# A change to a kernel

A Trainium2 kernel in Tile for eight cores. Each change is traced through the code before it is run; then its result is given, and at the end why.

## The inputs

From the reference program:

~~~python
kernel_name = 'mk_adaln_d1_jaxref_r4_faec64'
~~~

The reference program's inputs, by name, type and shape, before any split over the cores:

~~~text
L0_attn_x: bfloat16 [4, 1024, 1024]
L0_attn_wq_w: bfloat16 [1024, 1024]
L0_attn_wq_b: bfloat16 [1024]
L0_attn_wk_w: bfloat16 [1024, 256]
L0_attn_wk_b: bfloat16 [256]
L0_attn_wv_w: bfloat16 [1024, 256]
L0_attn_wv_b: bfloat16 [256]
L0_attn_wo_w: bfloat16 [1024, 1024]
L0_attn_wo_b: bfloat16 [1024]
L0_ffn_router_w: bfloat16 [4, 1024]
L0_ffn_A: bfloat16 [4, 16, 1024]
L0_ffn_B: bfloat16 [4, 1024, 16]
L0_c: bfloat16 [4, 1024]
L0_wmod: bfloat16 [1024, 6144]
~~~

## The kernel

This version passes the check below. Lines that stand in the diff are not repeated here, as marked.

~~~python
import contextlib
import math
import numpy as np
import concourse.bass as bass
import concourse.tile as tile
from concourse import mybir
from concourse.libnrt import PhysicalAddress, get_dma_mask_from_physical, logical_to_physical_core_id
F32 = mybir.dt.float32
F16 = mybir.dt.float16
BF16 = mybir.dt.bfloat16
ALU = mybir.AluOpType
AF = mybir.ActivationFunctionType
AX = mybir.AxisListType
PSUM = bass.MemoryType.PSUM
EXP_SHIFT = -72.0
CHUNKS = [(0, 256), (256, 128), (384, 128)]
ENGINES_SAME, ENGINES_CROSS = 16, 8
SYNC_DEP = mybir.DependencyInfo(mybir.DependencyClass.Sync, mybir.DependencyReason.DATA)
def input_shard_spec():
    return {"L0_attn_x": (("core_a", "core_b"), "hbm", None)}
def _peer(arm, rank):
    phys = logical_to_physical_core_id(arm.logical - arm.logical % 8 + rank, arm.node_id_4)
    me = int(arm) % 128
    pa = PhysicalAddress.from_phys(phys, node_id=arm.node_id_4)
    mask = get_dma_mask_from_physical(me, phys)
# ... lines 26 to 51 stand in the diff
    wq, wk, wv, wo = (ins["L0_attn_w%s_w" % k] for k in "qkvo")
    bq, bk, bv, bo = (ins["L0_attn_w%s_b" % k] for k in "qkvo")
    router, A, B = ins["L0_ffn_router_w"], ins["L0_ffn_A"], ins["L0_ffn_B"]
    out = outs[0][:, :, :].rearrange("b s d -> (b s) d")
    groups = [list(range(8))]
    pool_only = [mybir.EngineType.Pool]
    in_order = {mybir.EngineType.PE, mybir.EngineType.Activation, mybir.EngineType.DVE}
    pid = nc.partition_id()
    batch = pid // 2
    def after(inst, *earlier):
        for e in earlier:
            tc.add_manual_dep(inst.ins, e.ins.name, SYNC_DEP, reason="keeps the DMA queues free for the exchange")
    with (
        tc.sbuf_pool(name="cst", bufs=1) as cst,
        tc.sbuf_pool(name="wrk", bufs=2) as wrk,
        tc.sbuf_pool(name="ppool", bufs=10) as ppool,
        tc.tile_pool(name="psS", bufs=3, space=PSUM) as psS,
        tc.tile_pool(name="psO", bufs=1, space=PSUM) as psO,
        tc.tile_pool(name="psM", bufs=1, space=PSUM) as psM,
        tc.tile_pool(name="dram", bufs=1, space=bass.MemoryType.DRAM) as dram,
        contextlib.ExitStack() as stack,
    ):
        nc.scalar.preload_act_table_set("natural_log_exp_and_others")
        csb = cst.tile([32, 128], BF16, name="csb")
        nc.sync.dma_start(csb[:], cin[:, :].rearrange("b (c p) -> (b c) p", p=128))
        ident_d = nc.inline_tensor(np.eye(128, dtype=np.float32))
        identf = cst.tile([128, 128], F32, name="identf")
        nc.scalar.dma_start(identf[:], ident_d[:])
        xs = cst.tile([128, 4, 1024], BF16, name="xs")
        xrows = x[0].rearrange("(t p) d -> p t d", p=128)
        wmA = cst.tile([128, 8, 256], BF16, name="wmA")
        wmB = cst.tile([128, 8, 512], BF16, name="wmB")
        wmv = wmod[:, :].rearrange("(c p) n -> p c n", p=128)
        for t in range(2):
            nc.sync.dma_start(xs[:, t], xrows[:, t])
        nc.sync.dma_start(wmA[:], wmv[:, :, bass.ds(pid * 256, 256)])
        for t in range(2, 4):
            nc.sync.dma_start(xs[:, t], xrows[:, t])
        wks = cst.tile([128, 8, 256], BF16, name="wks")
# ... lines 91 to 109 stand in the diff
        V = [[cst.tile([128, 4, 4, 33], F16, name="V%d%d" % (k, i)) for i in range(2)] for k in range(2)]
        land = dram.tile([3, 8, 128, 1024], BF16, name="land")
        last = cst.tile([128, 2, 8, 512], BF16, name="last")
        cc = stack.enter_context(tc.collective(
            replica_groups=groups, sems=11,
# ... lines 115 to 131 stand in the diff
            mps = psM.tile([128, nb, 4], F32, tag="m", name="mps")
            for c in range(8):
                for j in range(nb):
                    nc.tensor.matmul(
# ... lines 136 to 219 stand in the diff
                for c in range(8):
                    nc.tensor.matmul(
# ... lines 222 to 242 stand in the diff
            wov = wo[:, :].rearrange("(cc j f d) n -> j d cc f n", cc=2, j=4, f=4)
            for j in range(4):
                for i in range(2):
                    after(nc.sync.dma_start(wos[32 * j : 32 * j + 32, 4 * i : 4 * i + 4], wov[j, :, i]), evacs["v1"])
            after(nc.sync.dma_start(arows[0:64, :], A[:, :, :].rearrange("e r d -> (e r) d")), evacs["v1"])
# ... lines 248 to 256 stand in the diff
        ARM = cst.tile([128, 8, 68], F16, name="ARM")
        abias = cst.tile([128, 68], F32, name="abias")
        bg = cst.tile([128, 8, 64], F16, name="bg")
        BG = cst.tile([64, 1024], F16, name="BG")
        gah = cst.tile([128, 8], F16, name="gah")
# ... lines 262 to 271 stand in the diff
                nc.vector.tensor_scalar_add(sgn[:], sgn[:], -1.0)
                nc.vector.tensor_mul(g_, g_, sgn[:])
# ... lines 274 to 291 stand in the diff
                for k in range(4):
                    c = hf * 4 + k
                    nc.tensor.transpose(ps[:, k], arows[:, c * 128 : (c + 1) * 128], identb[0:68, 0:68])
                nc.vector.tensor_copy(ART[:, hf * 4 : hf * 4 + 4], ps[:])
# ... lines 296 to 400 stand in the diff
                cols = slice(nh * 512, (nh + 1) * 512)
# ... lines 402 to 443 stand in the diff
            top = wrk.tile([128, 8], F32, name="top", tag="top")
# ... lines 445 to 452 stand in the diff
                gt[:].rearrange("p e o -> p (e o)"), ml[:, 64:68], top[:, 1:2], ex[:], ALU.is_ge, ALU.mult, accum_out=gs[:]
            )
            nc.vector.reciprocal(gs[:], gs[:])
            mg = wrk.tile([128, 4, 16], F16, name="mg", tag="mg")
# ... lines 457 to 468 stand in the diff
                nc.tensor.matmul(ps[:], mgT[:], BG[:, cols], start=True, stop=True)
# ... lines 470 to 476 stand in the diff
        def send(t, nh):
            cols = slice(0, 1024) if nh is None else slice(nh * 512, (nh + 1) * 512)
            sem = s_y[t + (nh or 0)]
            whole = land[t] if nh is None else last[:, nh]
            for arm in tc.SwitchCoreId(pool_only):
                rank = arm.logical % 8
                if rank == 0:
                    cc.wait_inc(sem, 3 * ENGINES_SAME + 4 * ENGINES_CROSS, acquire=[whole])
                else:
                    to, n = _peer(arm, 0)
                    assert n == (ENGINES_SAME if rank < 4 else ENGINES_CROSS)
                    dst = land[t, rank] if nh is None else last[:, nh, rank]
                    cc.remote_dma(dst, ysb[:, t, cols], remote_sem=sem, **to)
            with tc.If(pid == 0):
                nc.sync.dma_start(ov[t, :, 0, cols], ysb[:, t, cols])
                if nh is None:
                    nc.sync.dma_start(ov[t, :, 1:8], land[t, 1:8].rearrange("r p d -> p r d"))
                else:
                    nc.sync.dma_start(ov[t, :, 1:4, cols], last[:, nh, 1:4])
# ... lines 496 to 516 stand in the diff
~~~

## The check

Each version is built for the chip and then run in the instruction-level simulator with its race detector on. The run must end, and the outputs must be finite and agree with the reference within bounds. A version can fail by a data race, a semaphore race, a deadlock, NaN or inf, wrong values, a read of memory that it has not written, or a refusal by the build. The simulator fills memory that was never written with NaN and refuses most reads of bytes that still belong to an earlier tile. Tile gives a tile its slot at its first write; tiles of one tag take their slots in the order in which the code first writes them, while other ready work may be reordered; a deadlock over slots is found when the kernel is built. The race detector takes semaphore waits and drains, with what follows from them, as order. Queue order serves between TensorE's matmuls and transposes, except in the row-tile case below; on another engine it does not order a compute instruction's write after an earlier compute instruction's read, whatever the distance. It also counts as data races, when nothing orders them, two engines on one PSUM bank and 32-partition quadrant, reads included; two matmuls from different row tiles of one tiling mode into one bank and quadrant; and two Pool instructions in which different Q7 cores both read or both write the same 16 partitions, the cores being counted from each operand's start partition. A wait on an engine's compute instruction covers its earlier compute instructions. Most reads of SBUF or PSUM bytes last written under another tensor's name are refused, padding included.

## Change 1, to the kernel above

~~~diff
--- before.py
+++ after.py
@@ -26,26 +26,46 @@
     return {"pid": pa.pnc, "routing_id": pa.rid, "dma_engine_mask": mask}, bin(mask).count("1")
 class Jobs:
     def __init__(self):
-        self.queue, self.credit = [], 0.0
+        self.queue, self.now, self.credit = [], 0, 0.0
     def add(self, name, gen):
-        self.queue.append((name, gen))
-    def step(self):
-        name, gen = self.queue[0]
+        self.queue.append([name, gen, 0])
+    def advance(self, job):
         try:
-            return next(gen)
+            size, wait, held = next(job[1])
         except StopIteration:
-            self.queue.pop(0)
-            return 0.0
+            self.queue.remove(job)
+            return 0.0, False
+        job[2] = self.now + wait
+        if held:
+            self.queue.remove(job)
+            self.queue.insert(0, job)
+            job[2] = self.now
+        self.held = held
+        return size, held
+    held = False
     def spend(self, credit):
-        self.credit = min(self.credit + credit, 2 * credit)
-        while self.queue and self.credit > 0:
-            self.credit -= self.step()
+        self.now += 1
+        self.credit = min(self.credit, 0.0) + credit
+        while self.credit > 0:
+            job = next((j for j in self.queue if j[2] <= self.now), None)
+            if job is None:
+                return
+            was_held = self.held
+            size, held = self.advance(job)
+            self.credit -= size
+            if was_held and not held:
+                self.credit = min(self.credit, 0.0)
     def finish(self, name):
-        while any(n == name for n, _ in self.queue):
-            self.step()
+        while any(j[0] == name for j in self.queue):
+            job = self.queue[0] if self.held else next(j for j in self.queue if j[0] == name)
+            self.advance(job)
     def drain(self):
         while self.queue:
-            self.step()
+            self.now += 1
+            for job in list(self.queue):
+                if job in self.queue and job[2] <= self.now:
+                    while self.advance(job)[1]:
+                        pass
 def kernel(tc, ins, outs):
     nc = tc.nc
     x, wmod, cin = ins["L0_attn_x"], ins["L0_wmod"], ins["L0_c"]
@@ -91,19 +111,13 @@
         nc.sync.dma_start(wks[:], wk[:, :].rearrange("(c p) n -> p c n", p=128))
         brow = cst.tile([10, 128], BF16, name="brow")
         for i in range(2):
-            nc.scalar.dma_start(
+            nc.gpsimd.dma_start(
                 brow[4 * i : 4 * i + 4, :].rearrange("g (j d) -> g j d", j=4),
                 bq[512 * i : 512 * i + 512].rearrange("(j f d) -> f j d", j=4, f=4),
             )
-        nc.scalar.dma_start(brow[8:10, :], bk[:].rearrange("(g p) -> g p", p=128))
+        nc.gpsimd.dma_start(brow[8:10, :], bk[:].rearrange("(g p) -> g p", p=128))
         bvb = cst.tile([128, 256], BF16, name="bvb")
-        nc.scalar.dma_start(bvb[:], bv[:].unsqueeze(0).to_broadcast([128, 256]))
-        ident = cst.tile([128, 128], F16, name="ident")
-        nc.vector.tensor_copy(ident[:], identf[:])
-        identb = cst.tile([128, 128], BF16, name="identb")
-        nc.vector.tensor_copy(identb[:], identf[:])
-        epsv = cst.tile([128, 1], F32, name="epsv")
-        nc.vector.memset(epsv[:], 1e-5)
+        nc.gpsimd.dma_start(bvb[:], bv[:].unsqueeze(0).to_broadcast([128, 256]))
         mallA = cst.tile([128, 8, 8], F32, name="mallA")
         mallB = cst.tile([128, 8, 16], F32, name="mallB")
         KT = [cst.tile([128, 2, 512], F16, name="KT%d" % k) for k in range(2)]
@@ -115,17 +129,23 @@
             shared_outs=[mallA[:], mallB[:], KT[1][:], V[1][0][:], V[1][1][:], land[:], last[:]],
         ))
         s_mod, s_k, s_v, s_y = cc.sems[0:2], cc.sems[2:4], cc.sems[4:6], cc.sems[6:11]
+        stack.enter_context(tc.manual_schedule(engines=in_order))
+        epsv = cst.tile([128, 1], F32, name="epsv")
+        nc.vector.memset(epsv[:], 1e-5)
         sil = cst.tile([32, 128], F32, name="sil")
         nc.vector.tensor_scalar(sil[:], csb[:], -80.0, -1.0, ALU.max, ALU.mult)
         nc.scalar.activation(sil[:], sil[:], AF.Exp)
-        nc.vector.tensor_scalar_add(sil[:], sil[:], 1.0)
-        nc.vector.reciprocal(sil[:], sil[:])
+        nc.scalar.activation(sil[:], sil[:], AF.Ln, bias=1.0)
+        nc.scalar.activation(sil[:], sil[:], AF.Exp, scale=-1.0)
+        ident = cst.tile([128, 128], F16, name="ident")
+        nc.vector.tensor_copy(ident[:], identf[:])
+        identb = cst.tile([128, 128], BF16, name="identb")
+        nc.vector.tensor_copy(identb[:], identf[:])
         silh = cst.tile([32, 128], F16, name="silh")
         nc.vector.tensor_mul(silh[:], sil[:], csb[:])
         tp = psM.tile([128, 32], F16, tag="m", name="tp")
         nc.tensor.transpose(tp[:], silh[:], ident[0:32, 0:32])
         silT = cst.tile([128, 4, 8], F16, name="silT")
-        nc.vector.tensor_copy(silT[:].rearrange("p b c -> p (b c)"), tp[:])
         modA = cst.tile([128, 16], F32, name="modA")
         modB = cst.tile([128, 32], F32, name="modB")
         def modulation(wm, nb, mall, sem, mod):
@@ -136,84 +156,118 @@
                         mps[:, j, :], wm[:, c, j * 128 : (j + 1) * 128], silT[:, :, c],
                         start=(c == 0 and j == 0), stop=(c == 7 and j == nb - 1),
                     )
+            yield
             mloc = cst.tile([128, nb * 4], F32, name="mloc%d" % nb)
-            copy = nc.vector.tensor_copy(mloc[:], mps[:].rearrange("p j b -> p (j b)"))
+            evacs["mod%d" % nb] = nc.vector.tensor_copy(mloc[:], mps[:].rearrange("p j b -> p (j b)"))
             inc = cc.remote_dma_broadcast_einops(mall[:], mloc[:], remote_sem=sem, repeat="R p f -> S p R f")
             cc.wait_inc(sem, inc, acquire=[mall[:]])
-            return copy
-        def pick_batch(mall, mod):
+            yield
             nc.vector.tensor_copy(
                 mod[:], mall[:].rearrange("p r (j b) -> p (r j) b", b=4)[:, :, bass.ds(batch, 1)].rearrange("p n b -> p (n b)")
             )
-        gate1 = modulation(wmA, 2, mallA, s_mod[0], modA)
-        pick_batch(mallA, modA)
+            yield
+        evacs = {}
         sa, ca = modA[:, 0:8], modA[:, 8:16]
         ga, sb, cb, gb = (modB[:, 8 * v : 8 * v + 8] for v in range(4))
-        nc.vector.tensor_scalar_add(ca, ca, 1.0)
-        wqs = cst.tile([128, 8, 1024], BF16, name="wqs")
-        wqv = wq[:, :].rearrange("(c p) n -> p c n", p=128)
-        wvs = cst.tile([128, 8, 256], BF16, name="wvs")
-        after(nc.sync.dma_start(wqs[:, :, 0:512], wqv[:, :, 0:512]), gate1)
-        after(nc.sync.dma_start(wvs[:], wv[:, :].rearrange("(c p) n -> p c n", p=128)), gate1)
-        def layernorm(src, dst):
-            st = wrk.tile([128, 2, 6], F32, name="st", tag="st")
-            nc.vector.bn_stats(st[:, 0], src[:, 0:512])
-            nc.vector.bn_stats(st[:, 1], src[:, 512:1024])
-            mv = wrk.tile([128, 2], F32, name="mv", tag="mv")
-            nc.vector.bn_aggr(mv[:], st[:].rearrange("p a b -> p (a b)"))
-            lnv = wrk.tile([128, 1], F32, name="lnv", tag="lnv")
-            nc.scalar.activation(lnv[:], mv[:, 1:2], AF.Ln, bias=epsv[:])
-            rstd = wrk.tile([128, 1], F32, name="rstd", tag="rstd")
-            nc.scalar.activation(rstd[:], lnv[:], AF.Exp, scale=-0.5)
-            nc.vector.tensor_scalar(dst, src, mv[:, 0:1], rstd[:], ALU.subtract, ALU.mult)
+        first_mod = modulation(wmA, 2, mallA, s_mod[0], modA)
         hT = cst.tile([128, 8, 512], F16, name="hT")
         xh = cst.tile([128, 4, 1024], F16, name="xh", tag="xh_osb")
         tps = [psS.tile([128, 4, 512], F16, tag="s", name="tps%d" % k) for k in range(2)]
         warm = psO.tile([128, 512], F32, tag="o", name="warm")
-        for t in range(4):
-            layernorm(xs[:, t], xh[:, t])
-            for k in range(5):
+        stats = [cst.tile([128, 12], F32, name="st%d" % t) for t in range(4)]
+        mvs = [cst.tile([128, 4], F32, name="mv%d" % t) for t in range(4)]
+        def ln_stats(t):
+            nc.vector.bn_stats(stats[t][:, 0:6], xs[:, t, 0:512])
+            nc.vector.bn_stats(stats[t][:, 6:12], xs[:, t, 512:1024])
+            nc.vector.bn_aggr(mvs[t][:, 0:2], stats[t][:])
+            nc.scalar.activation(mvs[t][:, 2:3], mvs[t][:, 1:2], AF.Ln, bias=epsv[:])
+            nc.scalar.activation(mvs[t][:, 2:3], mvs[t][:, 2:3], AF.Exp, scale=-0.5)
+        def ln_apply(t, on_act):
+            mean, rstd, nmr = mvs[t][:, 0:1], mvs[t][:, 2:3], mvs[t][:, 3:4]
+            if on_act:
+                nc.vector.scalar_tensor_tensor(nmr, mean, -1.0, rstd, ALU.mult, ALU.mult)
+                nc.scalar.activation(xh[:, t], xs[:, t], AF.Identity, bias=nmr, scale=rstd)
+            else:
+                nc.vector.tensor_scalar(xh[:, t], xs[:, t], mean, rstd, ALU.subtract, ALU.mult)
+        def turn(t):
+            for c in range(8):
+                nc.tensor.transpose(tps[c // 4][:, c % 4, t * 128 : (t + 1) * 128], xh[:, t, c * 128 : (c + 1) * 128], ident[:])
+        def warm_up(t, n):
+            for k in range(n):
                 nc.tensor.matmul(warm[:], identb[:], xs[:, t, 0:512], start=True, stop=True)
-            for c in range(8):
-                nc.tensor.transpose(tps[c // 4][:, c % 4, t * 128 : (t + 1) * 128], xh[:, t, c * 128 : (c + 1) * 128], ident[:])
+        bps = psM.tile([128, 10], BF16, tag="m", name="bps")
+        bcol = cst.tile([128, 10], F32, name="bcol")
+        ln_stats(0)
+        nc.vector.tensor_copy(silT[:].rearrange("p b c -> p (b c)"), tp[:])
+        warm_up(0, 5)
+        ln_stats(1)
+        ln_apply(0, True)
+        turn(0)
+        next(first_mod)
+        ln_apply(1, True)
+        ln_stats(2)
+        next(first_mod)
+        turn(1)
+        ln_stats(3)
+        ln_apply(2, True)
+        warm_up(1, 2)
+        nc.tensor.transpose(bps[:], brow[:], identb[0:10, 0:10])
+        nc.vector.tensor_copy(bcol[:], bps[:])
+        ln_apply(3, False)
+        turn(2)
+        warm_up(2, 2)
+        turn(3)
+        next(first_mod)
+        nc.vector.tensor_scalar_add(ca, ca, 1.0)
         for c in range(8):
             src = tps[c // 4][:, c % 4]
-            if c % 2 == 0:
+            if c not in (1, 3, 6):
                 nc.vector.tensor_scalar(hT[:, c], src, ca[:, c : c + 1], sa[:, c : c + 1], ALU.mult, ALU.add)
             else:
                 nc.scalar.activation(hT[:, c], src, AF.Identity, bias=sa[:, c : c + 1], scale=ca[:, c : c + 1])
-        bps = psM.tile([128, 10], BF16, tag="m", name="bps")
-        nc.tensor.transpose(bps[:], brow[:], identb[0:10, 0:10])
-        bcol = cst.tile([128, 10], F32, name="bcol")
-        nc.vector.tensor_copy(bcol[:], bps[:])
+        wqs = cst.tile([128, 8, 1024], BF16, name="wqs")
+        wqv = wq[:, :].rearrange("(c p) n -> p c n", p=128)
+        wvs = cst.tile([128, 8, 256], BF16, name="wvs")
+        after(nc.sync.dma_start(wqs[:, :, 0:512], wqv[:, :, 0:512]), evacs["mod2"])
+        after(nc.sync.dma_start(wvs[:], wv[:, :].rearrange("(c p) n -> p c n", p=128)), evacs["mod2"])
         for i in range(2):
             nc.gpsimd.memset(V[0][i][:, :, :, 32:33], 1.0)
         QT = cst.tile([128, 8, 512], F16, name="QT")
         wqg = wqs[:].rearrange("p c (i j f d) -> p c i f j d", i=2, j=4, f=4)
         wqp = cst.tile([128, 8, 8, 128], BF16, name="wqp")
-        evacs = {}
         def send_pair(dst, src, sem):
             for arm in tc.SwitchCoreId(pool_only):
                 to, n = _peer(arm, (arm.logical % 8) ^ 1)
                 assert n == ENGINES_SAME
                 cc.remote_dma(dst, src, remote_sem=sem, **to)
             cc.wait_inc(sem, ENGINES_SAME, acquire=[dst])
+        def pieces(c):
+            return c in (2, 5)
         def k_proj(i, pool, tag):
             ps = pool.tile([128, 512], F32, tag=tag, name="kps")
             for c in range(8):
                 nc.tensor.matmul(ps[:], wks[:, c, i * 128 : (i + 1) * 128], hT[:, c], start=(c == 0), stop=(c == 7))
-                if c % 2:
-                    yield 2.0
-            evacs["k%d" % i] = nc.vector.tensor_scalar_add(KT[0][:, i], ps[:], bcol[:, 8 + i : 9 + i])
+                if pieces(c):
+                    yield 3.0, 0, True
+            for h in range(2):
+                evacs["k%d" % i] = nc.vector.tensor_scalar_add(
+                    KT[0][:, i, 256 * h : 256 * h + 256], ps[:, 256 * h : 256 * h + 256], bcol[:, 8 + i : 9 + i]
+                )
             send_pair(KT[1][:, i], KT[0][:, i], s_k[i])
+            yield 2.0, 0, False
+        def q_order(g):
+            nc.vector.tensor_copy(wqp[:, g].rearrange("p c (j d) -> p c j d", d=32), wqg[:, :, g // 4, g % 4])
         def q_proj(g, pool, tag):
-            nc.vector.tensor_copy(wqp[:, g].rearrange("p c (j d) -> p c j d", d=32), wqg[:, :, g // 4, g % 4])
+            if g:
+                q_order(g)
             ps = pool.tile([128, 512], F32, tag=tag, name="qps")
             for c in range(8):
                 nc.tensor.matmul(ps[:], wqp[:, g, c], hT[:, c], start=(c == 0), stop=(c == 7))
-                if c % 2:
-                    yield 2.0
-            nc.vector.tensor_scalar_add(QT[:, g], ps[:], bcol[:, g : g + 1])
+                if pieces(c):
+                    yield 3.0, 0, True
+            for h in range(2):
+                nc.vector.tensor_scalar_add(QT[:, g, 256 * h : 256 * h + 256], ps[:, 256 * h : 256 * h + 256], bcol[:, g : g + 1])
+            yield 2.0, 0, False
         def v_proj(i, pool, tag):
             ps = pool.tile([128, 4, 4, 32], F32, tag=tag, name="vps")
             for t in range(4):
@@ -222,21 +276,26 @@
                         ps[:, t].rearrange("p j d -> p (j d)"), hT[:, c, t * 128 : (t + 1) * 128], wvs[:, c, i * 128 : (i + 1) * 128],
                         start=(c == 0), stop=(c == 7),
                     )
-                yield 2.0
+                if t < 3:
+                    yield 2.0, 0, True
             evacs["v%d" % i] = nc.vector.tensor_add(
                 V[0][i][:, :, :, 0:32], ps[:],
                 bvb[:, i * 128 : (i + 1) * 128].rearrange("p (j d) -> p j d", d=32).unsqueeze(1).to_broadcast([128, 4, 4, 32]),
             )
             send_pair(V[1][i][:], V[0][i][:], s_v[i])
-        for gen in (k_proj(0, psS, "s"), q_proj(0, psM, "m"), v_proj(0, psS, "s")):
+            yield 2.0, 0, False
+        q_order(0)
+        for gen in (k_proj(0, psS, "s"), q_proj(0, psM, "m")):
             for _ in gen:
                 pass
-        after(nc.sync.dma_start(wqs[:, :, 512:1024], wqv[:, :, 512:1024]), evacs["v0"])
-        after(nc.sync.dma_start(wmB[:], wmv[:, :, bass.ds(2048 + pid * 512, 512)]), evacs["v0"])
         wos = cst.tile([128, 8, 1024], BF16, name="wos")
         arows = cst.tile([68, 1024], BF16, name="arows")
         bsb = cst.tile([128, 8, 4, 16], BF16, name="bsb")
         bob = cst.tile([128, 1024], BF16, name="bob")
+        def middle_loads():
+            after(nc.sync.dma_start(wqs[:, :, 512:1024], wqv[:, :, 512:1024]), evacs["v0"])
+            after(nc.sync.dma_start(wmB[:], wmv[:, :, bass.ds(2048 + pid * 512, 512)]), evacs["v0"])
+            yield 0.0, 0, False
         def late_loads():
             first = nc.sync.dma_start(bob[:], bo[:].unsqueeze(0).to_broadcast([128, 1024]))
             after(first, evacs["v1"])
@@ -248,9 +307,9 @@
             after(nc.sync.dma_start(arows[64:68, :], router[:, :]), evacs["v1"])
             for e in range(4):
                 after(nc.sync.dma_start(bsb[:, :, e], B[e].rearrange("(c p) r -> p c r", p=128)), evacs["v1"])
-            yield 0.0
+            yield 0.0, 0, False
         wog = wos[:].bitcast(F16)
-        gabc = cst.tile([128, 1024], F32, name="gabc")
+        gabc = cst.tile([128, 1024], F16, name="gabc")
         gw = cst.tile([128, 1024], F32, name="gw")
         xb3 = cst.tile([128, 1024], F32, name="xb3")
         ART = cst.tile([128, 8, 68], F16, name="ART")
@@ -262,10 +321,11 @@
         sbh = cst.tile([128, 8], F16, name="sbh")
         sgn = cst.tile([128, 8], F32, name="sgn")
         def second_modulation():
-            modulation(wmB, 4, mallB, s_mod[1], modB)
-            yield 1.0
-        def gates():
-            pick_batch(mallB, modB)
+            mod = modulation(wmB, 4, mallB, s_mod[1], modB)
+            next(mod)
+            next(mod)
+            yield 2.0, 4, False
+            next(mod)
             nc.vector.tensor_scalar_add(cb, cb, 1.0)
             for g_ in (ga, gb):
                 nc.vector.tensor_scalar(sgn[:], g_, 0.0, 2.0, ALU.is_ge, ALU.mult)
@@ -274,18 +334,20 @@
                 nc.vector.scalar_tensor_tensor(g_, g_, 0.25, sgn[:], ALU.max, ALU.mult)
             nc.vector.tensor_copy(gah[:], ga)
             nc.vector.tensor_copy(sbh[:], sb)
-            yield 1.0
+            yield 1.0, 1, False
+        def gates():
             for hf in range(2):
                 ps = psM.tile([128, 512], F32, tag="m", name="gps")
                 for k in range(4):
                     c = hf * 4 + k
                     nc.tensor.matmul(ps[:, k * 128 : (k + 1) * 128], gah[:, c : c + 1].to_broadcast([128, 128]), ident[:], start=True, stop=True)
                 nc.vector.tensor_copy(gabc[:, hf * 512 : (hf + 1) * 512], ps[:])
-                yield 1.0
-            for c in range(8):
-                nc.gpsimd.tensor_mul(wog[:, c], wos[:, c], gabc[:])
+                yield 1.0, 1, False
             nc.gpsimd.tensor_mul(gw[:], bob[:], gabc[:])
             nc.gpsimd.tensor_add(xb3[:], xs[:, 3], gw[:])
+            for c in range(8):
+                nc.vector.tensor_mul(wog[:, c], wos[:, c], gabc[:])
+                yield 0.5, 1, False
         def ffn_weights():
             for hf in range(2):
                 ps = psM.tile([128, 4, 68], BF16, tag="m", name="aps")
@@ -296,105 +358,84 @@
                 for k in range(4):
                     c = hf * 4 + k
                     nc.vector.tensor_scalar_mul(ARM[:, c], ART[:, c], cb[:, c : c + 1])
-                yield 1.0
+                yield 1.0, 1, False
             ps = psM.tile([128, 68], F32, tag="m", name="abps")
             for c in range(8):
                 nc.tensor.matmul(ps[:], sbh[:, c : c + 1].to_broadcast([128, 128]), ART[:, c], start=(c == 0), stop=(c == 7))
             nc.vector.tensor_copy(abias[:], ps[:])
-            yield 1.0
+            yield 1.0, 1, False
             for c in range(8):
                 nc.vector.tensor_scalar(bg[:, c], bsb[:, c].rearrange("p e r -> p (e r)"), gb[:, c : c + 1], 4.0, ALU.mult, ALU.mult)
-            yield 1.0
+            yield 1.0, 1, False
             ps = psM.tile([64, 8, 128], F16, tag="m", name="bgps")
             for c in range(8):
                 nc.tensor.transpose(ps[:, c], bg[:, c], ident[:])
             nc.vector.tensor_copy(BG[:], ps[:].rearrange("p c q -> p (c q)"))
-            yield 2.0
+            yield 2.0, 1, False
         scale = 1.0 / math.sqrt(32.0)
         osb = cst.tile([128, 4, 1024], F16, name="osb", tag="xh_osb")
-        def attention(q0, nq, jobs, credit, own_first):
+        ptiles, otile = {}, {}
+        def scores(ch, g, kg):
+            q0, nq = CHUNKS[ch]
+            kpu = 512 // nq
+            sp = [psS.tile([128, 2, kpu, nq], F32, tag="s", name="sp%d" % hp) for hp in range(2)]
+            for kk in range(kpu):
+                for j in range(4):
+                    kt = kg * kpu + kk
+                    nc.tensor.matmul(
+                        sp[j // 2][:, j % 2, kk, :],
+                        KT[kt // 4][32 * j : 32 * j + 32, g // 4, kt % 4 * 128 : (kt % 4 + 1) * 128],
+                        QT[32 * j : 32 * j + 32, g, q0 : q0 + nq],
+                        start=True, stop=True,
+                    )
+            for hp in range(2):
+                pt = ppool.tile([128, 2, kpu, nq], BF16, tag="p", name="pt")
+                nc.scalar.activation(pt[:], sp[hp][:], AF.Exp, bias=EXP_SHIFT, scale=scale)
+                ptiles[ch, g, kg, hp] = pt
+        def pv(ch, g, kg):
+            q0, nq = CHUNKS[ch]
             nqt, kpu = nq // 128, 512 // nq
-            per_g = 8 // kpu
-            pairs = [(g, kg) for g in range(8) for kg in range(per_g)]
-            score_order = list(pairs)
-            if own_first:
-                h = per_g // 2
-                own = [(g, kg) for g in range(2) for kg in range(h)]
-                peer = [(g, kg) for g in range(2) for kg in range(h, per_g)]
-                score_order = own + peer + pairs[2 * per_g :]
-            pv_order = list(pairs)
-            ptiles, otile, done = {}, {}, set()
-            def scores(pr, hp):
-                g, kg = pr
-                sp = psS.tile([128, 2, kpu, nq], F32, tag="s", name="sp")
+            last_kg = 8 // kpu - 1
+            if kg == 0:
+                otile[0] = psO.tile([128, nqt, 4, 33], F32, tag="o", name="ot")
+            ot = otile[0]
+            for hp in range(2):
+                pt = ptiles.pop((ch, g, kg, hp))
                 for kk in range(kpu):
+                    kt = kg * kpu + kk
                     for j2 in range(2):
                         j = hp * 2 + j2
-                        kt = kg * kpu + kk
-                        nc.tensor.matmul(
-                            sp[:, j2, kk, :],
-                            KT[kt // 4][32 * j : 32 * j + 32, g // 4, kt % 4 * 128 : (kt % 4 + 1) * 128],
-                            QT[32 * j : 32 * j + 32, g, q0 : q0 + nq],
-                            start=True, stop=True,
-                        )
-                pt = ppool.tile([128, 2, kpu, nq], BF16, tag="p", name="pt")
-                nc.scalar.activation(pt[:], sp[:], AF.Exp, bias=EXP_SHIFT, scale=scale)
-                ptiles[pr, hp] = pt
-            def pv(pr):
-                g, kg = pr
-                if kg == 0:
-                    otile[g] = psO.tile([128, nqt, 4, 33], F32, tag="o", name="ot")
-                ot = otile[g]
-                for hp in range(2):
-                    pt = ptiles.pop((pr, hp))
-                    for kk in range(kpu):
-                        kt = kg * kpu + kk
-                        for j2 in range(2):
-                            j = hp * 2 + j2
-                            for t in range(nqt):
-                                nc.tensor.matmul(
-                                    ot[:, t, j, :], pt[:, j2, kk, t * 128 : (t + 1) * 128], V[kt // 4][g // 4][:, kt % 4, j, :],
-                                    start=(kg == 0 and hp == 0 and kk == 0 and j2 == 0 and t == 0),
-                                    stop=(kg == per_g - 1 and hp == 1 and kk == kpu - 1 and j2 == 1 and t == nqt - 1),
-                                )
-                if kg == per_g - 1:
-                    rl = wrk.tile([128, nqt, 4, 1], F32, name="rl", tag="rl")
-                    nc.vector.reciprocal(rl[:], ot[:, :, :, 32:33])
-                    t0 = q0 // 128
-                    nc.vector.tensor_mul(
-                        osb[:, t0 : t0 + nqt, g * 128 : (g + 1) * 128].rearrange("p t (j d) -> p t j d", d=32),
-                        ot[:, :, :, 0:32], rl[:].to_broadcast([128, nqt, 4, 32]),
-                    )
-            for pr in score_order:
-                jobs.finish("q%d" % pr[0])
-                if pr[0] >= 4:
-                    jobs.finish("v1")
-                scores(pr, 0)
-                scores(pr, 1)
-                jobs.spend(credit)
-                for _ in range(2):
-                    if pv_order and pv_order[0] in done:
-                        pv(pv_order.pop(0))
-                done.add(pr)
-            while pv_order:
-                pv(pv_order.pop(0))
+                        for t in range(nqt):
+                            nc.tensor.matmul(
+                                ot[:, t, j, :], pt[:, j2, kk, t * 128 : (t + 1) * 128], V[kt // 4][g // 4][:, kt % 4, j, :],
+                                start=(kg == 0 and hp == 0 and kk == 0 and j2 == 0 and t == 0),
+                                stop=(kg == last_kg and hp == 1 and kk == kpu - 1 and j2 == 1 and t == nqt - 1),
+                            )
+            if kg == last_kg:
+                rl = wrk.tile([128, nqt, 4, 1], F32, name="rl", tag="rl")
+                nc.vector.reciprocal(rl[:], ot[:, :, :, 32:33])
+                t0 = q0 // 128
+                nc.vector.tensor_mul(
+                    osb[:, t0 : t0 + nqt, g * 128 : (g + 1) * 128].rearrange("p t (j d) -> p t j d", d=32),
+                    ot[:, :, :, 0:32], rl[:].to_broadcast([128, nqt, 4, 32]),
+                )
+                if g == 7:
+                    for t in range(t0, t0 + nqt):
+                        jobs.add("tail%d" % t, tail(t))
         ysb = cst.tile([128, 4, 1024], BF16, name="ysb")
         def tail(t):
             final = t == 3
             pool, tag = (psS, "s") if final else (psM, "m")
             ps = pool.tile([128, 8, 128], F16, tag=tag, name="otp")
             oT = wrk.tile([128, 8, 128], F16, name="oT", tag="oT")
-            for hf in range(2):
-                for c in range(4 * hf, 4 * hf + 4):
-                    nc.tensor.transpose(ps[:, c], osb[:, t, c * 128 : (c + 1) * 128], ident[:])
-                if not final:
-                    yield 1.0
-                if final and hf == 0:
-                    nc.scalar.copy(oT[:, 0:4], ps[:, 0:4])
-                elif final:
-                    nc.vector.tensor_copy(oT[:, 4:8], ps[:, 4:8])
-            if not final:
+            for c in range(8):
+                nc.tensor.transpose(ps[:, c], osb[:, t, c * 128 : (c + 1) * 128], ident[:])
+            if final:
+                nc.scalar.copy(oT[:, 0:4], ps[:, 0:4])
+                nc.vector.tensor_copy(oT[:, 4:8], ps[:, 4:8])
+            else:
                 nc.vector.tensor_copy(oT[:], ps[:])
+            yield 2.0, 1, False
             x1 = wrk.tile([128, 1024], F32, name="x1", tag="x1")
             st = wrk.tile([128, 2, 6], F32, name="st2", tag="st2")
             for nh in range(2):
@@ -402,42 +443,43 @@
                 ps = pool.tile([128, 512], F32, tag=tag, name="wops")
                 for c in range(8):
                     nc.tensor.matmul(ps[:], oT[:, c], wog[:, c, cols], start=(c == 0), stop=(c == 7))
-                    if c % 2:
-                        yield 2.0
+                    if pieces(c):
+                        yield 3.0, 0, True
                 if final:
                     nc.vector.tensor_add(x1[:, cols], ps[:], xb3[:, cols])
+                    nc.vector.bn_stats(st[:, nh], x1[:, cols])
                 else:
                     nc.vector.tensor_add(x1[:, cols], ps[:], gw[:, cols])
                     nc.gpsimd.tensor_add(x1[:, cols], x1[:, cols], xs[:, t, cols])
-                nc.vector.bn_stats(st[:, nh], x1[:, cols])
+                yield 2.0, 1 + 2 * nh, False
+            if not final:
+                for nh in range(2):
+                    nc.vector.bn_stats(st[:, nh], x1[:, nh * 512 : (nh + 1) * 512])
             mv = wrk.tile([128, 2], F32, name="mv2", tag="mv2")
             nc.vector.bn_aggr(mv[:], st[:].rearrange("p a b -> p (a b)"))
-            lnv = wrk.tile([128, 1], F32, name="lnv2", tag="lnv2")
-            nc.scalar.activation(lnv[:], mv[:, 1:2], AF.Ln, bias=epsv[:])
+            yield 0.0, 1, False
             rstd = wrk.tile([128, 1], F32, name="rstd2", tag="rstd2")
-            nc.scalar.activation(rstd[:], lnv[:], AF.Exp, scale=-0.5)
+            nc.scalar.activation(rstd[:], mv[:, 1:2], AF.Ln, bias=epsv[:])
+            nc.scalar.activation(rstd[:], rstd[:], AF.Exp, scale=-0.5)
+            yield 0.0, 1, False
             xh2 = wrk.tile([128, 1024], F16, name="xh2", tag="xh2")
             for nh in range(2):
                 cols = slice(nh * 512, (nh + 1) * 512)
                 nc.vector.tensor_scalar(xh2[:, cols], x1[:, cols], mv[:, 0:1], rstd[:], ALU.subtract, ALU.mult)
-            yield 1.0
+            yield 0.0, 1, False
             ps = pool.tile([128, 8, 128], F16, tag=tag, name="htp")
             hT2 = wrk.tile([128, 8, 128], F16, name="hT2", tag="hT2")
-            for hf in range(2):
-                for c in range(4 * hf, 4 * hf + 4):
-                    nc.tensor.transpose(ps[:, c], xh2[:, c * 128 : (c + 1) * 128], ident[:])
-                if not final:
-                    yield 1.0
-                if final and hf == 0:
-                    nc.scalar.copy(hT2[:, 0:4], ps[:, 0:4])
-                elif final:
-                    nc.vector.tensor_copy(hT2[:, 4:8], ps[:, 4:8])
-            if not final:
+            for c in range(8):
+                nc.tensor.transpose(ps[:, c], xh2[:, c * 128 : (c + 1) * 128], ident[:])
+            if final:
+                nc.scalar.copy(hT2[:, 0:4], ps[:, 0:4])
+                nc.vector.tensor_copy(hT2[:, 4:8], ps[:, 4:8])
+            else:
                 nc.vector.tensor_copy(hT2[:], ps[:])
+            yield 2.0, 1, False
             ps = pool.tile([128, 68], F32, tag=tag, name="mips")
             for c in range(8):
                 nc.tensor.matmul(ps[:], hT2[:, c], ARM[:, c], start=(c == 0), stop=(c == 7))
-            yield 1.0
             ml = wrk.tile([128, 72], F32, name="ml", tag="ml")
             nc.vector.memset(ml[:, 68:72], -3.0e38)
             nc.vector.tensor_add(ml[:, 0:68], ps[:], abias[:])
@@ -445,8 +487,10 @@
             nc.vector.max(top[:], ml[:, 64:72])
             nm = wrk.tile([128, 1], F32, name="nm", tag="nm")
             nc.vector.tensor_scalar_mul(nm[:], top[:, 0:1], -1.0)
+            yield 2.0, 1, False
             ex = wrk.tile([128, 4], F32, name="ex", tag="ex")
             nc.scalar.activation(ex[:], ml[:, 64:68], AF.Exp, bias=nm[:])
+            yield 0.0, 1, False
             gt = wrk.tile([128, 4, 1], F32, name="gt", tag="gt")
             gs = wrk.tile([128, 1], F32, name="gs", tag="gs")
             nc.vector.scalar_tensor_tensor(
@@ -457,12 +501,12 @@
             nc.vector.scalar_tensor_tensor(
                 mg[:], ml[:, 0:64].rearrange("p (e r) -> p e r", r=16), gs[:], gt[:].to_broadcast([128, 4, 16]), ALU.mult, ALU.mult
             )
-            yield 1.0
+            yield 0.0, 1, False
             ps = pool.tile([64, 128], F16, tag=tag, name="mgps")
             nc.tensor.transpose(ps[:], mg[:].rearrange("p e r -> p (e r)"), ident[:])
             mgT = wrk.tile([64, 128], F16, name="mgT", tag="mgT")
             nc.vector.tensor_copy(mgT[:], ps[:])
-            yield 1.0
+            yield 1.0, 1, False
             for nh in range(2):
                 cols = slice(nh * 512, (nh + 1) * 512)
                 ps = pool.tile([128, 512], F32, tag=tag, name="dps")
@@ -470,7 +514,7 @@
                 nc.vector.tensor_add(ysb[:, t, cols], ps[:], x1[:, cols])
                 if final:
                     send(t, nh)
-                yield 1.0
+                yield 1.0, 1, False
             if not final:
                 send(t, None)
         ov = out.rearrange("(r t p) d -> t p r d", t=4, p=128)
@@ -496,21 +540,41 @@
                     nc.scalar.dma_start(ov[t, :, 4:8, cols], last[:, nh, 4:8])
         jobs = Jobs()
         jobs.add("q1", q_proj(1, psM, "m"))
-        jobs.add("q2", q_proj(2, psM, "m"))
+        jobs.add("v0", v_proj(0, psM, "m"))
+        jobs.add("middle", middle_loads())
+        for g in (2, 3):
+            jobs.add("q%d" % g, q_proj(g, psM, "m"))
         jobs.add("k1", k_proj(1, psM, "m"))
         jobs.add("v1", v_proj(1, psM, "m"))
         jobs.add("late", late_loads())
-        jobs.add("q3", q_proj(3, psM, "m"))
         jobs.add("q4", q_proj(4, psM, "m"))
         jobs.add("mod", second_modulation())
-        jobs.add("q5", q_proj(5, psM, "m"))
-        jobs.add("q6", q_proj(6, psM, "m"))
+        for g in (5, 6, 7):
+            jobs.add("q%d" % g, q_proj(g, psM, "m"))
         jobs.add("gates", gates())
-        jobs.add("q7", q_proj(7, psM, "m"))
         jobs.add("ffn", ffn_weights())
-        with tc.manual_schedule(engines=in_order):
-            for q0, nq in CHUNKS:
-                attention(q0, nq, jobs, 2.5, q0 == 0)
-                for t in range(q0 // 128, (q0 + nq) // 128):
-                    jobs.add("tail%d" % t, tail(t))
-            jobs.drain()
+        steps = []
+        for ch, (q0, nq) in enumerate(CHUNKS):
+            steps += [(ch, g, kg) for g in range(8) for kg in range(8 * nq // 512)]
+        half = 4 * CHUNKS[0][1] // 512
+        own = [(0, g, kg) for g in range(2) for kg in range(half)]
+        peer = [(0, g, kg) for g in range(2) for kg in range(half, 2 * half)]
+        order = own + peer + steps[4 * half :]
+        credits = {1: 0.0, 2: 8.0, 3: 4.0, 4: 4.0}
+        done = set()
+        for n, step in enumerate(order):
+            if step[0] == 0:
+                jobs.finish("q%d" % step[1])
+                if step[1] >= 4:
+                    jobs.finish("v1")
+            scores(*step)
+            jobs.spend(credits.get(n + 1, 3.0 if n < 28 else 2.5))
+            if n >= 3:
+                jobs.finish("v0")
+                for _ in range(2):
+                    if steps and steps[0] in done:
+                        pv(*steps.pop(0))
+            done.add(step)
+        while steps:
+            pv(*steps.pop(0))
+        jobs.drain()
~~~

### Trace

1. Hunks in order.
 - `Jobs`: triples with a wake time, a clock `now`, a `held` flag; `finish` runs only the named job.
 - Bias loads move to the gpsimd queue.
 - `manual_schedule` now covers everything after the collective; silu uses Exp/Ln/Exp on ScalarE.
 - `modulation` becomes a generator with three yields; tag "m" is touched by `tp`, `mps`, `bps`.
 - Layernorm is split into `ln_stats`, `ln_apply`, `turn`.
 - `k_proj`, `q_proj`, `v_proj` evacuate and yield triples; `v_proj(0)` moves to psM "m".
 - `middle_loads` is a job; `gates` puts `wog` on VectorE with an F16 `gabc`.
 - Attention becomes `scores`/`pv`; the `sp` tiles of a step are written interleaved.
 - `tail` yields with waits; its tiles are in `wrk`, `bufs=2`.
 - The main loop runs 64 steps with a credit table.

2. Is the silu legal? `bias=1.0` is an immediate, like `EXP_SHIFT` in the old code; the Trainium skill (ScalarE page) allows immediate bias and scale. The value is exp(-ln(1+e^-c)), the sigmoid. It holds.

3. Can tag "m" (one slot) block in the prologue? First writes run `tp`, `mps`, `bps`. `tp` is read by the `silT` copy before `next(first_mod)`; `mps` is read by `mloc` on the second `next`; only then comes `nc.tensor.transpose(bps[:], ...)`. Three `next` calls meet three yields. No block.

4. Layernorm: `nmr` is -mean·rstd, so Identity with scale `rstd` gives the same value. On VectorE, `nmr` of tile 0 follows the stats of tile 1, and it waits on ScalarE work issued earlier. No cycle. `evacs["mod2"]` is set with nb=2 before `after` reads it.

5. Do the `sp` tiles mix row tiles in a bank? `sp[j // 2][:, j % 2, kk, :]` gives each j 512 fp32, one whole bank, so each row group has its own bank. Slot reuse waits on the Exp read. The two `sp` tiles plus one spare fit the three slots.

6. Run the jobs by hand. Queue: q1, v0, middle, q2, q3, k1, v1, late, q4, mod, q5, q6, q7, gates, ffn. A projection costs 3, 3, 2.
 - n=1, credit 8: q1 complete. n=2 and n=3, credit 4 each: v0 complete, before the first `pv`.
 - n=4 to 6: middle, q2. n=7 to 9: q3. n=10 to 12: k1. n=13 to 15: v1, whose last evacuation is at n=15.
 - n=16 (g=4): `finish("q4")` runs q4 whole; middle already issued its half of `wqs`, and k1 is done. Then late, mod (wake 21) and the first part of q5.
 - q5 ends at n=18, q6 at n=21, mod's second part comes at n=22, q7 at n=24. All precede their groups.

7. Does a tail read `wog` before `gates` writes it? Gates begins at n=25, with `wog` 0 at n=27 and one slice a step up to slice 7 at n=34. `pv(0,7,3)` runs at n=32 and adds tail0 and tail1. At n=33 tail0 only transposes. At n=34 gates is first in the queue and writes slice 7, then tail0 starts its `wog` matmuls. ffn finished its last weights at n=29. Program order is right, by one position.

8. Does any yield leave an "m" tile open to another job? Inside `k_proj`, `q_proj`, `v_proj` and the `wops` loop the yields carry True, which puts the job first with a wake time of now; other yields follow the read of `ps`. So "m" closes.

9. What of tiles that live across non-held yields? `x1` is `wrk.tile([128, 1024], F32, name="x1", tag="x1")`, and `wrk` has `bufs=2`. It is first written by `nc.vector.tensor_add(x1[:, cols], ps[:], gw[:, cols])` and last read by `nc.vector.tensor_add(ysb[:, t, cols], ps[:], x1[:, cols])` near the end of the tail. Three tails between those lines would need three slots. With 2.5 credit per step:
 - n=34 (now 35): tail0 3 held, credit -1. n=35: 3 held, -1.5. n=36: evacuation, first `x1` slot, -1.
 - n=37, 38: tail0 3 and 3, credit -2. n=39 (now 40): evacuation 2 with wait `1 + 2 * nh` = 3, wake 43, credit -1.5.
 - n=40: gates ends; tail1 transposes, -1. n=41 (now 42): tail1 3 held, moved to the front, -1.5. n=42: -2. n=43: evacuation, second `x1` slot, -1.5.
 - n=44 (now 45): tail1 stands before tail0 in the queue and is ready, so tail1 takes 3, -2. n=45: -2.5. n=46: credit 0, nothing runs. n=47 (now 48): evacuation, wake 51, credit cut to 0.
 - n=48 (now 49): tail0 does bn, wake 50. Afterwards `pv(1,7,1)` adds tail2.

10. Continue with tail2.
 - n=49 (now 50): tail0 does rstd (wake 51); tail2 transposes, size 2.
 - n=50 (now 51): tail1 does bn; tail0 does `xh2` (wake 52); tail2 takes 3 held and moves to the front, credit -0.5.
 - n=51: tail2 takes 3 held, -1.
 - n=52 (now 53), credit 1.5: tail2, still first, finishes its matmuls and emits its `tensor_add` into a third `x1`.

 Tail0 has not yet emitted `htp`, `mips`, `mgps` or either `dps` add; tail1 is at bn. Both their `x1` tiles are live.

11. Can the third write be passed over? `in_order` contains DVE, and `stack.enter_context(tc.manual_schedule(engines=in_order))` covers this code. The third write sits ahead of tail0's remaining VectorE work, including its final `x1` reads. The write needs a slot whose release needs those later reads, and those reads stand behind the write on the same engine. That is a closed wait. The old loop could not reach it: its `step` always took `queue[0]`, so one tail finished before the next began.

12. Other `wrk` tags: `oT` of tail0 is released after its wops matmuls, before tail2 writes, so it closes. The final tail's use of psS is never reached.

13. Weighing: the numbers, PSUM use and projection order hold as traced. The fault is fixed by the Python emission order, hence the same on every schedule: three live `x1` tiles on two slots with VectorE in order. It should be met as a slot deadlock when the kernel is built, ahead of any simulation.

Verdict before the run: it deadlocks (chance of passing: 4 in 100).

### Result

The version deadlocked.

~~~text
concourse.bass_interp.DeadlockException: Deadlock detected!
Tile x1_4506 (needed by I-4597, InstTensorTensor from kernel.py::452) is waiting for a slot of tag 'x1' (without tag= or offset=, a tile's tag is its name) of pool 'wrk' (bufs=2); all of that tag's slots are held by x1_3782, x1_4098.
Tile wops_4640 (needed by I-4641, InstMatmult from kernel.py::445) is waiting for a slot of tag 'm' of pool 'psM' (bufs=1); all of that tag's slots are held by wops_4508.
If the tiles on a line above must be live at the same time, raise bufs= for their tag or give some of them another tag.
Core 0, ins I-4598, InstTensorTensor from kernel.py::453 deadlocked waiting for instruction I-4597, InstTensorTensor from kernel.py::452 to complete in instruction I-4598
Core 0, ins I-4616, InstReciprocal from kernel.py::416 deadlocked waiting for instruction I-4597, InstTensorTensor from kernel.py::452 to start in instruction I-4616
Core 0, ins I-4617, InstTensorTensor from kernel.py::418 deadlocked waiting for instruction I-4616, InstReciprocal from kernel.py::416 to complete in instruction I-4617
Core 0, ins I-4642, InstMatmult from kernel.py::445 deadlocked waiting for instruction I-4641, InstMatmult from kernel.py::445 to start in instruction I-4642
Core 0, ins I-4643, InstMatmult from kernel.py::445 deadlocked waiting for instruction I-4642, InstMatmult from kernel.py::445 to start in instruction I-4643
Core 0, ins I-4645, InstMatmult from kernel.py::409 deadlocked waiting for instruction I-4643, InstMatmult from kernel.py::445 to start in instruction I-4645
Core 0, ins I-4646, InstMatmult from kernel.py::409 deadlocked waiting for instruction I-4645, InstMatmult from kernel.py::409 to start in instruction I-4646
Core 0, ins I-4647, InstMatmult from kernel.py::409 deadlocked waiting for instruction I-4645, InstMatmult from kernel.py::409 to start in instruction I-4647
Core 0, ins I-4648, InstMatmult from kernel.py::409 deadlocked waiting for instruction I-4646, I
~~~

## Trying a fix

Steps 9 to 11 found it: x1_3782 and x1_4098 are the tiles of tail0 and tail1, x1_4506 is tail2's, and I-4597 is its first write. The wops_4640 line follows, since I-4597 has not read wops_4508. The repair must supply a third `x1`.

~~~diff
--- before.py
+++ after.py
@@ -437,5 +437,5 @@
                 nc.vector.tensor_copy(oT[:], ps[:])
             yield 2.0, 1, False
-            x1 = wrk.tile([128, 1024], F32, name="x1", tag="x1")
+            x1 = cst.tile([128, 1024], F32, name="x1", tag=("wmA", "wks", "wvs", "wmB")[t])
             st = wrk.tile([128, 2, 6], F32, name="st2", tag="st2")
             for nh in range(2):
~~~

Each tail gets its own slot, that of a weight tile at least 4096 bytes wide whose last matmul is emitted before n=36, so no `x1` waits for another tail. SBUF use falls by 8 KiB. By the credits the other `wrk` tags need two slots at most, and tail0 ends before tail3 starts. The risks are reader lines not printed, the sharing of slots with loads, and a fault in timing or values that the deadlock hid. Chance of passing: 77 in 100.

The patched version passed the check.

The pass confirms that a slot of its own for each tail's `x1` removes the cycle; the patched version was not run on a chip. It cures the fault for the check and keeps the overlap of the tails. The waits that it adds are on matmuls emitted before n=36. It gives up only the free slots of four weight tiles. "The repair must supply a third `x1`" is too strong: holding tail2 back until tail0 ends would also avoid the wait.

## Why change 1 failed

The rule is that a slot is freed only by its tile's last use, and VectorE, which `in_order` names, is kept in program order. It comes from the code and the message: a first write that finds no free slot cannot be passed by a later release on that engine. Before the change `step` always took `self.queue[0]`, so one tail finished before the next began.

On a chip. The build stops while the instructions are being ordered, so no program exists and nothing reaches a chip.

The trace in hindsight. The forecast of a deadlock was right, by the reported cause. Step 11 decided it, on the counts of steps 9 and 10, which hold when recounted. Step 1 is false on one point that changes no count: `finish` does not run only the named job, because `job = self.queue[0] if self.held` runs a held job first, though no `finish` call that runs anything here finds another job held. Step 6 gives 3, 3, 2 as the cost of a projection; that holds for `q_proj` and `k_proj`, while `v_proj` yields 2.0 four times, which is also 8 in all and leaves the named steps as they are. The patched version passed with the lines of steps 2, 4, 5 and 7 unchanged, so the check found no fault in their values, order or row tiles.

To carry over. When a change lets generator jobs interleave that used to run one after another, count for each tag the tiles live between first write and last read across all jobs, against `bufs`. Where the engine is kept in program order, a first write past that count placed ahead of the releasing read, or ahead of work on that engine that this read depends on, is a deadlock.
